# A change to a kernel

A Trainium2 kernel in raw Bass. Each change is traced through the code before it is run; then its result is given, and at the end why.

## The inputs

From the reference program:

~~~python
kernel_name = 'mk_adaln_d1_jaxref_r4_392f64'
~~~

The reference program's inputs, by name, type and shape:

~~~text
L0_attn_x: float32 [8, 512, 256]
L0_attn_gamma_h: float32 [256]
L0_attn_wq_h: float32 [256, 512]
L0_attn_wkv_h: float32 [256, 1024]
L0_attn_wo_h: float32 [512, 256]
L0_attn_ln_g: float32 [256]
L0_attn_ln_b: float32 [256]
L0_attn_wqkv_l: float32 [256, 1536]
L0_attn_wo_l: float32 [512, 256]
L0_attn_rt_q: float32 [256]
L0_attn_rt_kv: float32 [256]
L0_ffn_W_fc: float32 [1024, 256]
L0_ffn_W_proj: float32 [256, 1024]
L0_c: float32 [8, 256]
L0_wmod: float32 [256, 1536]
~~~

## The kernel

This version passes the check below. Parts that the changes do not touch are left out, as marked.

~~~python
from contextlib import ExitStack
import numpy as np
import concourse.bass as bass
from concourse import mybir
F32 = mybir.dt.float32
F32R = mybir.dt.float32r
BF16 = mybir.dt.bfloat16
I32 = mybir.dt.int32
ALU = mybir.AluOpType
ACT = mybir.ActivationFunctionType
AX = mybir.AxisListType
P = 128
B, N, D = 8, 512, 256
H, DH = 8, 64
INNER = H * DH
W = 64
SEL = 256
F = 4 * D
STEPS = 5
T = N // P
KD = D // P
PAIRS = H // 2
NW = N // W
FT = F // P
WF_HIGH = 3 * KD
LOW_PARTS = 3 * KD + 1
LIGHT = PAIRS * T
HEAVY = PAIRS * (SEL // P)
# ... lines 29 to 35 stand in the diff
    2: [("HT", 1), ("Q", 2)],
    3: [("HV", 1)],
    4: [("K", 2)],
    5: [("Q", 3)],
    6: [("K", 3)],
    7: [("HV", 0), ("Z3", 0), ("Z3", 1)],
    8: [("FC", 0), ("FC", 1)],
    9: [("HQ", 0), ("FC", 2), ("YA", 0)],
    10: [("FC", 3), ("YA", 1), ("SR", 0)],
    11: [("FC", 4), ("YA", 2)],
# ... lines 46 to 48 left out
    15: [("YA", 6), ("ZT", 0)],
    16: [("YA", 7), ("ZT", 1), ("RK", 1)],
# ... lines 51 to 60 left out
FIRST_WEIGHTS = [u for units in FIRST_UNITS.values() for u in units]
MLP_UNITS = ("HO", "Z3", "FC", "YA")
NEXT_UNITS = ("ZT", "SR", "RK", "NQ", "NK", "NV")
PROJECTED_AHEAD = [("NQ", 1), ("NK", 1), ("NV", 0), ("NV", 1), ("NV", 2)]
def slot_units(slot, first, last):
    units = [u for u in SLOT_UNITS[slot]
             if not (first and u[0] in MLP_UNITS) and not (last and u[0] in NEXT_UNITS)]
    return units + FIRST_UNITS.get(slot, []) if first else units
def iteration_units(first, last):
    return [u for s in range(SLOTS) for u in slot_units(s, first, last)]
SEGMENTS = {
    "setup": [("SC", 0), ("MB", 0), ("MC", 0)] + [("MR", i) for i in range(3)],
    "start": [("ZT", 0), ("ZT", 1), ("SR", 0), ("NQ", 0), ("NK", 0), ("RK", 0), ("NV", 0), ("SR", 1), ("NV", 1),
              ("NQ", 1), ("NV", 2), ("RK", 1), ("NK", 1)],
    "first": iteration_units(True, False),
# ... lines 76 to 104 left out
    bank, before = i % BANKS, i // BANKS
# ... lines 106 to 110 left out
        return bank, b * USES["loop"][bank] + (before - USES["loop"][bank])
    return bank, before
def chunk_tokens(segment, i):
    if segment == "tail":
        half, f = divmod(i, FT)
        return f, slice(half * N // 2, (half + 1) * N // 2)
    return i, slice(0, N)
def norm_tokens(segment, i):
    half, k = divmod(i, KD)
    tiles = half_tiles(half if segment == "tail" else None)
# ... lines 121 to 131 stand in the diff
                       w_fc, w_proj, c, wmod, out):
    with ExitStack() as ctx:
        def sb(name, shape, dt=F32):
            return ctx.enter_context(nc.sbuf_tensor(name, shape, dt))
        def sem(name):
            return ctx.enter_context(nc.semaphore(name))
        mod_rows = nc.dram_tensor("mod_rows", [B, 4 * D], F32, kind="Internal").ap()
        sorted_rows = [nc.dram_tensor(f"sorted_rows{r}", [N, D], F32, kind="Internal").ap() for r in range(2)]
        routed_out = nc.dram_tensor("routed_out", [N, D], F32, kind="Internal").ap()
        ident = sb("ident", [P, P])
# ... lines 142 to 154 left out
        wo_light = sb("wo_light", [P, PAIRS, D])
        wo_heavy = sb("wo_heavy", [P, PAIRS, D])
        xa = sb("xa", [P, T, D])
        h1 = sb("h1", [P, T, D])
        hn = sb("hn", [P, T, D])
        bn6 = sb("bn6", [P, 3, T, 6])
        mv = sb("mv", [P, 3, T, 2])
        veps = sb("veps", [P, 4, T])
        rstd = sb("rstd", [P, 4, T])
        musq = sb("musq", [P, T])
# ... lines 165 to 172 stand in the diff
        late = sb("late", [P, 1792])
        score_row = late[:, 0:512]
        greater = late[:, 512:1536].bitcast(BF16).rearrange("p (t n) -> p t n", t=T)
        tie = late[:, 1536:1792].bitcast(BF16).rearrange("p (t n) -> p t n", t=T)
        qT = sb("qT", [P, 2, N])
        kT = sb("kT", [P, 2, N])
        v = sb("v", [P, T, INNER])
        v_r = sb("v_r", [P, SEL // P, INNER])
        probs = sb("probs", [P, T + 1, 2 * SEL])
        probsT = sb("probsT", [P, 512])
        row_min = sb("row_min", [P, 3, 2])
        row_sum = sb("row_sum", [P, 3, 2])
        row_inv = sb("row_inv", [P, 3, 2])
        loT = sb("loT", [P, PAIRS, N])
# ... lines 187 to 189 left out
        qT_r = qT[:, :, :].rearrange("p a (c n) -> p (a c) n", c=2)
        kT_r = kT[:, :, :].rearrange("p a (c n) -> p (a c) n", c=2)
# ... lines 192 to 198 left out
        h2T = xT
        hT = [sb(f"hT{i}", [P, 2, KD, SEL], F32R) for i in range(2)]
        hid = sb("hid", [P, 3, N])
        hid_parts = [sb(f"hid_parts{i}", [P, 2, N], F32R) for i in range(2)]
# ... lines 203 to 207 left out
        raw_wmod = [loT[:, 0:3, :].rearrange("p t n -> p (t n)"), late[:, 0:1536]]
        raw_wqkv = [hid[:, :, :].rearrange("p t n -> p (t n)"),
                    probs[:, 0:3, :].rearrange("p a n -> p (a n)")]
        raw_wq = loT[:, 2:4, :]
        raw_wkv = [hid[:, 0:2, :].rearrange("p t n -> p (t n)"), v_r[:, :, :].rearrange("p t n -> p (t n)")]
        raw_wfc = [x2[:, :, :], spikes[:, :, :].rearrange("p a n -> p (a n)").rearrange("p (t d) -> p t d", t=T)]
        raw_wproj = [membrane[:, :, :].rearrange("p a n -> p (a n)"), lx[:, :, :].rearrange("p a n -> p (a n)")]
        silu = hn[0:B, 0:3, :]
        siluT = sb("siluT", [P, KD, B])
        silu_first = h1[:, 0, :].rearrange("p (k n) -> p k n", k=KD)
# ... lines 218 to 232 stand in the diff
        small_loaded = sem("small_loaded")
        c_loaded = sem("c_loaded")
        wmod_norm_loaded = sem("wmod_norm_loaded")
        wmod_rest_loaded = sem("wmod_rest_loaded")
        wqkv_loaded = sem("wqkv_loaded")
        wr_loaded = sem("wr_loaded")
        wmlp_loaded = sem("wmlp_loaded")
        wo_loaded = sem("wo_loaded")
        exp_c = sem("exp_c")
        setup_chain = sem("setup_chain")
# ... lines 243 to 247 left out
        scores_ready = sem("scores_ready")
        min_ready = sem("min_ready")
        exp_ready = sem("exp_ready")
# ... lines 251 to 253 left out
        pT_copied = sem("pT_copied")
        oT_ready = sem("oT_ready")
        oT_copied = sem("oT_copied")
# ... lines 257 to 309 left out
        def mlp_weight(part, unit):
            kind, i = unit
            if kind == "WF":
                return wfcT[part][:, i // 2, (i % 2) * 512:(i % 2 + 1) * 512]
            return wprojT[part][:, 2 * i:2 * i + 2, :].rearrange("p a n -> p (a n)")
# ... lines 315 to 318 left out
        def square_low(eng, segment, b, i):
            _, cols = chunk_tokens(segment, i)
            low, count = low_made_of(segment, b, i)
            squared, square = (hid_squared, hid_square[:, cols]) if low is hid_low else \
                (tail_squared, hid_square[:, N // 2:N])
            if segment == "tail" and i % 2 == 0:
                square = hid_square[:, 0:N // 2]
# ... lines 326 to 330 left out
            eng.tensor_tensor(square, hid_relu[:, i % 2, cols], hid_relu[:, i % 2, cols],
# ... lines 332 to 334 left out
            eng.tensor_tensor(hid_parts[1][:, i % 2, cols], square, hid_parts[0][:, i % 2, cols].bitcast(F32),
                              ALU.subtract).then_inc(low, 1)
        def final(eng, n, half):
# ... lines 338 to 343 left out
            eng.tensor_tensor(sp2, sp2, x2[:, 2 * half:2 * half + 2, :], ALU.add).then_inc(final_ready, 1)
        def seal_waits(eng):
            eng.sem_inc(waits_passed, 1)
        block = ctx.enter_context(nc.Block())
        @block.sync
        def _(sp):
# ... lines 350 to 353 left out
            load_wmod(slice(0, 2 * D), wmod_norm_loaded)
# ... lines 355 to 357 left out
            for i, a in enumerate((rt_q, rt_kv)):
                sp.dma_start(router[:, i, :], a.partition_broadcast(P)).then_inc(small_loaded, 16)
            load_wmod(slice(2 * D, 6 * D), wmod_rest_loaded)
            sp.dma_start(raw_wkv[1], wkv_h[P:2 * P, :]).then_inc(wr_loaded, 16)
            sp.wait_ge(zeros_made, 1)
            sp.dma_start(routed_out[0:SEL, :].rearrange("(p r) d -> p (r d)", p=P),
                         probs[:, T, :]).then_inc(zero_rows_stored, 16)
# ... lines 365 to 379 left out
            def mod_row(n, first, last):
                row = mod_rows[n:n + 1, first * D:last * D] if isinstance(n, int) else \
                    mod_rows[bass.ds(n, 1), first * D:last * D]
                return row.rearrange("a n -> (a n)").partition_broadcast(P)
            def batch(t, n):
                a = t[n:n + 1] if isinstance(n, int) else t[bass.ds(n, 1)]
                return a.rearrange("a (t p) d -> p (a t) d", p=P)
            def load_sorted(segment, n):
# ... lines 388 to 391 left out
                for r in range(2):
                    sp.dma_start(routed[:, r, :, :], sorted_rows[r][N - SEL:N, :].rearrange(
# ... lines 394 to 398 left out
            def store_ho(segment, b):
# ... lines 400 to 402 left out
                sp.dma_start(routed_out[N - SEL:N, :].rearrange("(t p) d -> p t d", p=P),
                             ho).then_inc(ho_stored, 16)
            def iteration(segment, b, first=False, last=False):
# ... lines 406 to 411 left out
                if not first:
# ... lines 413 to 416 left out
                if not first:
# ... lines 418 to 423 left out
                if not first:
# ... lines 425 to 427 left out
            iteration("first", 0, first=True)
# ... lines 429 to 438 left out
        def _(pool):
            pool.memset(ident[:, :], 0.0).then_inc(consts_made, 1)
# ... lines 441 to 444 left out
            pool.affine_select(out=ident[:, :], in_=ident[:, :], compare_op=ALU.not_equal, fill=1.0, base=0,
                               pattern=[[-1, P]], channel_multiplier=1).then_inc(consts_made, 1)
            pool.affine_select(out=later[:, :], in_=later[:, :], compare_op=ALU.is_gt, fill=0.0, base=0,
                               pattern=[[1, P]], channel_multiplier=-1).then_inc(consts_made, 1)
            pool.memset(veps[:, :, :], 1.0).then_inc(final_ready, 1)
            pool.memset(probs[:, T - 1:T + 1, :], 0.0).then_inc(zeros_made, 1)
            pool.wait_ge(consts_made, 6)
            pool.wait_ge(final_ready, 1)
            def rstd_of(i, chain, count, tiles=range(T)):
                ts = slice(tiles.start, tiles.stop)
                pool.tensor_scalar(veps[:, i, ts], mv[:, i, ts, 1], 1e-5, 1.0, ALU.add, ALU.mult).then_inc(chain, 1)
# ... lines 456 to 461 left out
            def rstd2(n):
# ... lines 463 to 467 left out
                pool.tensor_tensor(musq[:, :], musq[:, :], mv[:, 1, :, 1], ALU.add).then_inc(pool_chain, 1)
# ... lines 469 to 482 left out
            def scatter(segment, n, r, t):
                if t == 0:
                    wait_drained(pool, segment, n - 1, ("RK", r))
                    pool.wait_ge(hn_ready, n + 1)
                    if not (isinstance(n, int) and n == 0):
# ... lines 488 to 491 left out
            def save_rank(n):
                if not (isinstance(n, int) and n == 0):
# ... lines 494 to 503 left out
                for t in range(T):
                    there = tail_gathered if in_tail and t >= T // 2 else rows_gathered
                    pool.indirect_dma_start(out=gathered[:, t, :], out_offset=None, in_=routed_out,
                                            in_offset=bass.IndirectOffsetOnAxis(ap=rank_kept[:, t:t + 1], axis=0)
                                            ).then_inc(there, 16)
            def rstd3(n, half=None):
                count = n + 1 + (half or 0)
                pool.wait_ge(mv3_ready, count)
                seal_waits(pool)
                rstd_of(2, pool_chain3, count, half_tiles(half)).then_inc(rstd3_ready, 1)
# ... lines 514 to 521 stand in the diff
                pool.wait_ge(lx_loaded, 16 * b + 16)
                wait_drained(pool, segment, b, ("LO", t))
                pool.tensor_tensor(lx[:, t, :], lx[:, t, :], lg[:, t % 2, :], ALU.add).then_inc(lx_ready, 1)
            def unit(segment, b, u):
                kind, i = u
                if kind == "FC":
                    if segment != "tail" or i % 2 == 0:
                        square_low(pool, segment, b, i)
                elif kind == "ZT":
                    low_part(segment, b, i)
                elif kind == "LO":
                    add_x(segment, b, i)
            def iteration(segment, b, first=False, last=False):
                for s in range(SLOTS):
                    for u in slot_units(s, first, last):
                        unit(segment, b, u)
                    if not first:
# ... lines 539 to 557 left out
                if not first:
# ... lines 559 to 563 left out
            pool.memset(probs[:, 0, :], 0.0).then_inc(zeros_made, 1)
# ... lines 565 to 569 left out
            iteration("first", 0, first=True)
# ... lines 571 to 580 left out
        def _(act):
# ... lines 582 to 585 left out
            act.activation(silu[:, 1, :], silu[:, 0, :], ACT.Exp, scale=-1.0).then_inc(exp_c, 1)
            act.wait_ge(wqkv_loaded, 32)
            for k in range(KD):
                act.activation(wqkv[0][:, k, :], raw_wqkv[k], ACT.Copy).then_inc(high_made, 1)
# ... lines 590 to 593 left out
            def query(segment, b, unit):
                kind, i = unit
                ps, free = drain(segment, b, unit)
                dst = qT_r[:, 2 * i:2 * i + 2, :] if kind == "HQ" else qT[:, i % 2, :]
                src = ps[:, :].rearrange("p (a n) -> p a n", a=2) if kind == "HQ" else ps[:, :]
                act.activation(dst, src, ACT.Copy, scale=-SCALE).then_inc(free, 1)
            def unit(segment, b, u):
                kind, i = u
                if kind in ("Q", "NQ", "HQ"):
                    query(segment, b, u)
                elif kind in ("K", "NK"):
                    ps, free = drain(segment, b, u)
                    act.activation(kT[:, i % 2, :], ps[:, :], ACT.Copy).then_inc(free, 1)
                elif kind == "HK":
                    ps, free = drain(segment, b, u)
                    act.activation(kT_r[:, 2 * i:2 * i + 2, :], ps[:, :].rearrange("p (a n) -> p a n", a=2),
                                   ACT.Copy).then_inc(free, 1)
                elif kind == "ZT":
# ... lines 612 to 617 left out
                    act.activation(full[:, i, :], ps[:, :], ACT.Identity, bias=ln_cols[:, 1, i:i + 1],
                                   scale=ln_cols[:, 0, i:i + 1]).then_inc(free, 1)
                elif kind == "Z3":
# ... lines 621 to 627 left out
                    col = slice(n, n + 1) if isinstance(n, int) else bass.ds(n, 1)
                    k, _, cols = norm_tokens(segment, i)
                    act.activation(full[:, k, cols], ps[:, cols], ACT.Identity, bias=shift_b[:, k, col],
                                   scale=scale_b[:, k, col]).then_inc(free, 1)
                elif kind in ("WF", "WP"):
                    ps, _ = drain(segment, b, u)
                    act.activation(mlp_weight(0, u), ps[:, :], ACT.Copy).then_inc(high_made, 1)
                elif kind == "SR":
# ... lines 636 to 638 left out
                    act.activation(score_row, ps[:, :], ACT.Copy).then_inc(free, 1)
                elif kind == "HT":
                    ps, _ = drain(segment, b, u)
                    for k in range(KD):
                        ins = act.activation(hT[0][:, i, k, :], ps[:, k * SEL:(k + 1) * SEL], ACT.Identity,
                                             scale=gamma_cols[:, 1, k:k + 1])
                    ins.then_inc(hT_high, 1)
                elif kind == "FC":
# ... lines 647 to 652 left out
                    _, cols = chunk_tokens(segment, i)
                    act.activation(hid_relu[:, i % 2, cols], ps[:, cols], ACT.Relu).then_inc(free, 1)
                    wait_drained(act, segment, b, u)
                    if i >= 2 or segment == "tail" or segment == "last":
                        act.wait_ge(hid_used, n - 1)
                    act.activation(hid_parts[0][:, i % 2, cols], hid_relu[:, i % 2, cols],
                                   ACT.Square).then_inc(hid_high, 1)
            def routed_weights(k):
                act.wait_ge(wr_loaded, 48)
                act.activation(wq_r[0][:, k, :], raw_wq[:, k, :], ACT.Copy).then_inc(high_made, 1)
                act.activation(wkv_r[0][:, k, :], raw_wkv[k], ACT.Copy).then_inc(high_made, 1)
            def exp_step(n, s):
                act.wait_ge(min_ready, n + 1)
# ... lines 666 to 691 stand in the diff
                    if first and s in (1, 2):
                        routed_weights(s - 1)
                    if not (first and s == 0):
                        copy_pT(n - 1, (s - 1) % SLOTS)
                    if not (last and s + 2 >= SLOTS):
                        exp_step(n + 2, (s + 2) % SLOTS)
                    for u in slot_units(s, first, last):
                        unit(segment, b, u)
                    if not (last and s + 1 >= SLOTS):
                        normalize(n + 1, (s + 1) % SLOTS)
# ... lines 702 to 706 left out
            iteration("first", 0, first=True)
# ... lines 708 to 710 left out
            copy_pT(SLOTS * B - 1, SLOTS - 1)
# ... lines 712 to 714 left out
        def _(pe):
            def fill(segment, b, unit):
                bank, before = bank_use(segment, b, unit)
                if not (isinstance(before, int) and before == 0):
                    pe.wait_ge(drained[bank], before)
                return ps_unit[bank], filled[bank]
            def split_product(ps, w, w_cols, a, a_cols):
                n = 0
                for k in range(KD):
                    for wi, ai in ((0, 0), (0, 1), (1, 0)):
                        ins = pe.matmul(ps, w(wi, k, w_cols), a(ai, k, a_cols), start=(n == 0), stop=(n == 3 * KD - 1))
                        n += 1
                return ins
            def unit(segment, b, u):
# ... lines 729 to 732 left out
                if segment == "first" and u in (("HV", 0), ("HV", 1)):
                    pe.wait_ge(low_made, LOW_PARTS)
                if segment == "first" and u == ("WF", 0):
                    pe.wait_ge(wmlp_loaded, 64)
                ps, full_bank = fill(segment, b, u)
                if kind in ("Q", "K", "NQ", "NK"):
                    if u == ("NQ", 0):
                        pe.wait_ge(xT_high, 2 * b + 4)
                        pe.wait_ge(xT_low, 2 * b + 4)
                    c0 = (0 if kind in ("Q", "NQ") else INNER) + i * P
# ... lines 743 to 749 stand in the diff
                        pe.wait_ge(sorted_loaded, 32 * b + 32)
                    for k in range(KD):
                        for t in range(2):
                            ins = pe.transpose(ps[:, k * SEL + t * P:k * SEL + t * P + P],
                                               routed[:, i, t, k * P:k * P + P], ident[:, :])
                elif kind in ("HQ", "HK"):
                    r = 0 if kind == "HQ" else 1
                    if i == 0:
                        pe.wait_ge(hT_high, 2 * b + 1 + r)
                        if bank_use(segment, b, u)[0] != bank_use(segment, b, ("HT", r))[0]:
                            wait_drained(pe, segment, b, ("HT", r))
                    w = wq_r if kind == "HQ" else wkv_r
                    for j in range(2):
                        c0 = (2 * i + j) * P
                        ins = split_product(ps[:, j * SEL:(j + 1) * SEL], lambda p, k, cc: w[p][:, k, cc],
                                            slice(c0, c0 + P), lambda p, k, cc: hT[p][:, r, k, cc], slice(0, SEL))
                elif kind == "HV":
                    ins = split_product(ps[:, :], lambda p, k, cc: hT[p][:, 1, k, cc], slice(i * P, i * P + P),
                                        lambda p, k, cc: wkv_r[p][:, k, cc], slice(INNER, 2 * INNER))
                elif kind == "LO":
                    pe.wait_ge(oT_copied, SLOTS * b + LIGHT)
# ... lines 771 to 773 left out
                elif kind == "HO":
                    pe.wait_ge(oT_copied, SLOTS * b)
# ... lines 776 to 778 left out
                elif kind == "ZT":
                    pe.wait_ge(z_ready, b + 2)
                    for t in range(T):
                        ins = pe.transpose(ps[:, t * P:(t + 1) * P], xa[:, t, i * P:(i + 1) * P], ident[:, :])
                elif kind == "Z3":
                    k, tiles, _ = norm_tokens(segment, i)
                    pe.wait_ge(z3_ready, b + (i // KD if segment == "tail" else 0))
                    for t in tiles:
                        ins = pe.transpose(ps[:, t * P:(t + 1) * P], gathered[:, t, k * P:(k + 1) * P], ident[:, :])
                elif kind == "WF":
                    k, g = divmod(i, 2)
                    for t in range(4):
                        ins = pe.transpose(ps[:, t * P:(t + 1) * P], raw_wfc[g][:, t, k * P:(k + 1) * P], ident[:, :])
                elif kind == "WP":
                    for a in range(2):
                        for dt in range(KD):
                            f = 2 * i + a
                            ins = pe.transpose(ps[:, a * D + dt * P:a * D + (dt + 1) * P],
                                               raw_wproj[dt][:, f * P:(f + 1) * P], ident[:, :])
                elif kind == "SR":
                    pe.wait_ge(score_ready, 2 * b + 3 + i)
                    for t in range(T):
                        ins = pe.transpose(ps[:, t * P:(t + 1) * P], score[:, i, t:t + 1].to_broadcast([P, P]),
                                           ident[:, :])
# ... lines 803 to 809 left out
                elif kind == "FC":
# ... lines 811 to 816 left out
                    f, cols = chunk_tokens(segment, i)
                    ins = split_product(ps[:, cols], lambda p, k, cc: wfcT[p][:, k, cc], slice(f * P, f * P + P),
                                        lambda p, k, cc: h2T[p][:, k, cc], cols)
                ins.then_inc(full_bank, 1)
            def project(segment, b, i):
                n = FT * (b - 1) + i
                f, tokens = chunk_tokens(segment, i)
                if i == 0:
                    pe.wait_ge(y_free, 2 * b)
                pe.wait_ge(hid_high, n + 1)
                pe.wait_ge(*low_made_of(segment, b, i))
                for t in range(tokens.start // P, tokens.stop // P):
                    for j, (hi, wi) in enumerate(((0, 0), (0, 1), (1, 0))):
                        ins = pe.matmul(ps_y[t // 2][:, (t % 2) * D:(t % 2 + 1) * D],
                                        hid_parts[hi][:, i % 2, t * P:(t + 1) * P], wprojT[wi][:, f, :],
                                        start=(f == 0 and t % 2 == 0 and j == 0),
# ... lines 833 to 841 stand in the diff
                    p, m = divmod(s, T)
                    if s == 0:
# ... lines 844 to 894 stand in the diff
                    n = SLOTS * b + s
                    if not (last and s + 2 >= SLOTS):
                        scores(segment, b, n + 2, (s + 2) % SLOTS)
                    for u in slot_units(s, first, last):
                        unit(segment, b, u)
                    turn(n, s)
                    if not (first and s == 0):
                        attend(segment, b, n - 1, (s - 1) % SLOTS)
                if not last:
                    wait_drained(pe, segment, b, *PROJECTED_AHEAD)
# ... lines 905 to 907 left out
            for k in range(KD):
                ins = pe.transpose(ps[:, k * B:(k + 1) * B], silu[:, 2, k * P:(k + 1) * P], ident[0:B, 0:B])
# ... lines 910 to 937 left out
            iteration("first", 0, first=True)
# ... lines 939 to 941 left out
            attend("tail", B, SLOTS * B - 1, SLOTS - 1)
# ... lines 943 to 945 left out
        def _(dve):
# ... lines 947 to 960 left out
            def center(n):
                if isinstance(n, int) and n == 0:
# ... lines 963 to 966 left out
                for t in range(T):
                    ins = dve.scalar_tensor_tensor(out=xa[:, t, :], in0=xa[:, t, :], scalar=mv[:, 0, t, 0:1],
                                                   in1=mod_a[:, 0, :], op0=ALU.subtract, op1=ALU.mult)
                ins.then_inc(ln_chain, 1)
            def modulate(n):
                dve.wait_ge(ln_chain, 3 * n + 2)
                dve.wait_ge(rstd1_ready, n + 1)
                for t in range(T):
                    ins = dve.scalar_tensor_tensor(out=h1[:, t, :], in0=xa[:, t, :], scalar=rstd[:, 0, t:t + 1],
                                                   in1=mod_a[:, 1, :], op0=ALU.mult, op1=ALU.add)
# ... lines 977 to 987 left out
            def router_scores(n, r):
                if isinstance(n, int) and n == 0 and r == 0:
# ... lines 990 to 992 left out
                for t in range(T):
                    ins = dve.tensor_tensor_reduce(products[:, t, :], h1[:, t, :], router[:, r, :], 1.0, 0.0,
                                                   ALU.mult, ALU.add, score[:, r, t:t + 1])
                ins.then_inc(score_ready, 1)
            def second_norm(n):
                dve.wait_ge(mv2_ready, n + 1)
                dve.wait_ge(rstd2_ready, n + 1)
                for t in range(T):
                    ins = dve.tensor_scalar(xa[:, t, :], h1[:, t, :], mv[:, 1, t, 0:1], rstd[:, 1, t:t + 1],
                                            ALU.subtract, ALU.mult)
                ins.then_inc(z_ready, 1)
            def compare(segment, n, r, tiles=range(T)):
# ... lines 1005 to 1009 left out
                for j in tiles:
                    s = score[:, r, j:j + 1]
                    e = (j + 1) * P
                    dve.tensor_scalar(greater[:, j, 0:e], score_row[:, 0:e], s, None, ALU.is_gt)
                    if j < T - 1:
                        dve.tensor_scalar(greater[:, j, e:N], score_row[:, e:N], s, None, ALU.is_ge)
                    ins = dve.scalar_tensor_tensor(out=tie[:, j, :], in0=score_row[:, j * P:e], scalar=s,
                                                   in1=later[:, :], op0=ALU.is_equal, op1=ALU.mult)
                if tiles.stop == T:
                    ins.then_inc(compared, 1)
            def high_part(segment, b, unit):
                kind, i = unit
# ... lines 1022 to 1029 stand in the diff
                    dve.tensor_tensor(parts[1][:, k, cols], full[:, k, cols], parts[0][:, k, cols].bitcast(F32),
                                      ALU.subtract).then_inc(h2_low, 1)
            def add_rows(n, half=None):
                dve.wait_ge(lx_ready, T * n + T)
                if half is None:
                    dve.wait_ge(rows_gathered, 64 * n + 64)
                elif half == 0:
                    dve.wait_ge(rows_gathered, 64 * n + 32)
                else:
                    dve.wait_ge(tail_gathered, 32)
                dve.wait_ge(final_ready, 2 * n + 1)
                ts = slice(half_tiles(half).start, half_tiles(half).stop)
                dve.tensor_tensor(x2[:, ts, :], lx[:, ts, :], gathered[:, ts, :], ALU.add).then_inc(x2_ready, 1)
# ... lines 1043 to 1053 left out
            def third_norm(n, half=None):
# ... lines 1055 to 1057 left out
                for t in half_tiles(half):
                    ins = dve.tensor_scalar(gathered[:, t, :], x2[:, t, :], mv[:, 2, t, 0:1], rstd[:, 2, t:t + 1],
                                            ALU.subtract, ALU.mult)
                ins.then_inc(z3_ready, 1)
            def neuron(b, half, step, chunks=FT):
                n = b - 1
                done = 2 * (STEPS - 1) * n + (STEPS - 1) * half
                yh = ps_y[half][:, :]
                spk = spikes[:, half, :]
                if step == 1:
                    dve.wait_ge(hid_used, FT * n + chunks)
                    dve.wait_ge(out_stored, 32 * n + 16)
                    dve.tensor_scalar(spk, yh, THRESHOLDS[0], None, ALU.is_gt).then_inc(lif_chain, 1)
                    return
                dve.wait_ge(lif_chain, done + step - 1)
                dve.scalar_tensor_tensor(out=spk, in0=yh, scalar=THRESHOLDS[step - 1], in1=spk, op0=ALU.is_gt,
# ... lines 1074 to 1090 stand in the diff
                    ps, free = drain(segment, b, u)
                    dve.wait_ge(high_made, WF_HIGH + FIRST_WEIGHTS.index(u) + 1)
                    dve.tensor_tensor(mlp_weight(1, u), ps[:, :], mlp_weight(0, u).bitcast(F32),
                                      ALU.subtract).then_inc(free, 1)
                elif kind in ("V", "NV", "HV"):
                    if segment == "start":
                        dve.wait_ge(mod_stored, 32)
                    ps, free = drain(segment, b, u)
                    dve.tensor_copy(v_r[:, i, :] if kind == "HV" else v[:, i, :], ps[:, :]).then_inc(free, 1)
                elif kind == "HT":
                    ps, free = drain(segment, b, u)
                    dve.wait_ge(hT_high, 2 * b + i + 1)
                    for k in range(KD):
                        ins = dve.scalar_tensor_tensor(
                            out=hT[1][:, i, k, :], in0=ps[:, k * SEL:(k + 1) * SEL], scalar=gamma_cols[:, 1, k:k + 1],
                            in1=hT[0][:, i, k, :].bitcast(F32), op0=ALU.mult, op1=ALU.subtract)
# ... lines 1107 to 1121 left out
                elif kind in ("ZT", "Z3"):
                    high_part(segment, b, u)
            def routed_weights(k):
                dve.wait_ge(high_made, KD + 1 + 2 * k)
                dve.tensor_tensor(wq_r[1][:, k, :], raw_wq[:, k, :], wq_r[0][:, k, :].bitcast(F32),
                                  ALU.subtract).then_inc(low_made, 1)
                dve.wait_ge(high_made, KD + 2 + 2 * k)
                dve.tensor_tensor(wkv_r[1][:, k, :], raw_wkv[k], wkv_r[0][:, k, :].bitcast(F32),
                                  ALU.subtract).then_inc(low_made, 1)
            NEURON = {17: [(0, 1), (0, 2)], 18: [(0, 3), (0, 4), (0, 5)], 19: [(1, 1), (1, 2)],
                      20: [(1, 3), (1, 4), (1, 5)]}
            def stages(segment, b, s, first, last):
                if not first:
# ... lines 1135 to 1150 left out
                    if s == 9:
                        router_scores(b + 1, 1)
                    if s == 10:
                        second_norm(b + 1)
                    if s in (11, 12):
                        compare(segment, b + 1, 0, range(2 * (s - 11), 2 * (s - 10)))
                    if s in (14, 15):
                        compare(segment, b + 1, 1, range(2 * (s - 14), 2 * (s - 13)))
            def iteration(segment, b, first=False, last=False):
                for s in range(SLOTS):
# ... lines 1161 to 1172 stand in the diff
                        unit(segment, b, u)
                    stages(segment, b, s, first, last)
            step = [0]
            def link(ins):
# ... lines 1177 to 1184 stand in the diff
            dve.tensor_tensor(silu[:, 2, :], silu[:, 0, :], silu[:, 1, :], ALU.mult).then_inc(silu_ready, 1)
            dve.memset(marks[:, 1:2], 0.0).then_inc(y_free, 2)
            dve.memset(marks[:, 2:3], 0.0).then_inc(out_stored, 16)
            ps, free = drain("setup", 0, ("SC", 0))
            columns = ps[:, 0:KD * B].rearrange("p (k b) -> p k b", k=KD)
            dve.tensor_copy(silu_first, columns[:, :, 0:1].to_broadcast([P, KD, P]))
            dve.tensor_copy(siluT[:, :, :], columns).then_inc(free, 1)
            stats1(0)
            ps, free = drain("setup", 0, ("MB", 0))
            dve.tensor_copy(mod_a[:, 1, :], ps[:, 0:D])
            dve.tensor_scalar(mod_a[:, 0, :], ps[:, D:2 * D], 1.0, None, ALU.add).then_inc(free, 1)
# ... lines 1196 to 1200 left out
            cols = ps[:, 0:4 * B].rearrange("p (q b) -> p q b", q=4)
            dve.tensor_copy(shift_b[:, :, :], cols[:, 0:KD, :])
            dve.tensor_scalar(scale_b[:, :, :], cols[:, KD:2 * KD, :], 1.0, None, ALU.add).then_inc(free, 1)
            second_norm(0)
            for k in range(KD):
                dve.wait_ge(high_made, k + 1)
                dve.tensor_tensor(wqkv[1][:, k, :], raw_wqkv[k], wqkv[0][:, k, :].bitcast(F32),
                                  ALU.subtract).then_inc(low_made, 1)
# ... lines 1209 to 1211 left out
            dve.tensor_scalar(mod_norm[:, 0:D], ps[0:B, D:2 * D], 1.0, None, ALU.add).then_inc(free, 1)
# ... lines 1213 to 1216 left out
            high_part("start", -1, ("ZT", 0))
            high_part("start", -1, ("ZT", 1))
# ... lines 1219 to 1222 left out
            link(dve.scalar_tensor_tensor(out=mod_gate, in0=gates_sign, scalar=-1.0, in1=gates_abs,
                                          op0=ALU.add, op1=ALU.mult))
# ... lines 1225 to 1238 left out
            iteration("first", 0, first=True)
# ... lines 1240 to 1242 left out
            copy_out(SLOTS * B - 2, SLOTS - 2)
            copy_out(SLOTS * B - 1, SLOTS - 1)
# ... lines 1245 to 1269 left out
def kernel(**inputs):
# ... lines 1271 to 1280 left out
    args.append(nc.dram_tensor("out_x", (B, N, D), F32, kind="ExternalOutput").ap())
    adaln_block_kernel(nc, *args)
    return _run(nc, [arrays], core_ids=[0]).results[0]["out_x"]
~~~

## The check

Each version is built for the chip and then run in the instruction-level simulator with its race detector on. The run must end, and the outputs must be finite and agree with the reference within bounds. A version can fail by a data race, a semaphore race, a deadlock, NaN or inf, wrong values, a read of memory that it has not written, or a refusal by the build. The simulator fills memory that was never written with NaN and refuses most reads of bytes that still belong to an earlier tile. The race detector takes semaphore waits and drains, with what follows from them, as order. Queue order serves between TensorE's matmuls and transposes, except in the row-tile case below; on another engine it does not order a compute instruction's write after an earlier compute instruction's read, whatever the distance. It also counts as data races, when nothing orders them, two engines on one PSUM bank and 32-partition quadrant, reads included; two matmuls from different row tiles of one tiling mode into one bank and quadrant; and two Pool instructions in which different Q7 cores both read or both write the same 16 partitions, the cores being counted from each operand's start partition. A wait on an engine's compute instruction covers its earlier compute instructions. Most reads of SBUF or PSUM bytes last written under another tensor's name are refused, padding included.

## Change 1, to the kernel above

~~~diff
--- before.py
+++ after.py
@@ -29,7 +29,6 @@
 SLOTS = LIGHT + HEAVY
 SCALE = DH ** -0.5
 BANKS = 2
-MASKED = 3.0e38
 SLOT_UNITS = {
     0: [("HT", 0), ("V", 3)],
     1: [("HO", 0), ("HO", 1)],
@@ -121,11 +120,15 @@
     return k, tiles, slice(tiles.start * P, tiles.stop * P)
 def half_tiles(half):
     return range(T) if half is None else range(half * T // 2, (half + 1) * T // 2)
-def score_columns(s):
+def score_columns(s, part):
     if s >= LIGHT:
         return 0, SEL
     m = s % T
-    return (W if m == 0 else 0), (SEL - W if m == T - 1 else SEL)
+    return (W if m == 0 and part == 0 else 0), (2 * W if m == T - 1 and part == 1 else 3 * W)
+def probs_columns(s, part):
+    lo, hi = score_columns(s, part)
+    first = part * SEL if s >= LIGHT else (1 - part) * 3 * W
+    return slice(first + lo, first + hi)
 def probs_buffer(s):
     return s % T if s < LIGHT else (1, 2, T)[(s - LIGHT) % 3]
 def adaln_block_kernel(nc, x, gamma_h, wq_h, wkv_h, wo_h, ln_g, ln_b, wqkv_l, wo_l, rt_q, rt_kv,
@@ -165,8 +168,7 @@
         score = sb("score", [P, 2, T])
         marks = sb("marks", [P, 4])
         full = sb("full", [P, 2, N])
-        xT_ring = [sb(f"xT{i}", [P, KD, W + N], F32R) for i in range(2)]
-        xT = [t[:, :, W:W + N] for t in xT_ring]
+        xT = [sb(f"xT{i}", [P, KD, N], F32R) for i in range(2)]
         rank = sb("rank", [P, 2, T], I32)
         rank_kept = sb("rank_kept", [P, T], I32)
         mod_a = full[:, 0, :].rearrange("p (a d) -> p a d", a=2)
@@ -218,15 +220,15 @@
         mod_norm, mod_gate, gates, gates_abs = (v[0:B, i, :] for i in range(4))
         gates_sign = probsT[0:B, :]
         ps_scores = ctx.enter_context(nc.psum_tensor("ps_scores", [P, 2, 512], F32))
-        ps_pT = ctx.enter_context(nc.psum_tensor("ps_pT", [P, 512], F32))
-        ps_oT = ctx.enter_context(nc.psum_tensor("ps_oT", [P, 512], F32))
+        ps_turned = ctx.enter_context(nc.psum_tensor("ps_turned", [P, 2, 512], F32))
+        ps_pT = ps_turned[:, :, 0:SEL]
+        ps_oT = ps_turned[:, :, SEL:SEL + P]
         ps_y = [ctx.enter_context(nc.psum_tensor(f"ps_y{i}", [P, 512], F32)) for i in range(2)]
         ps_unit = [ctx.enter_context(nc.psum_tensor(f"ps_unit{i}", [P, 512], F32)) for i in range(BANKS)]
         filled = [sem(f"filled{i}") for i in range(BANKS)]
         drained = [sem(f"drained{i}") for i in range(BANKS)]
         consts_made = sem("consts_made")
         zeros_made = sem("zeros_made")
-        masks_made = sem("masks_made")
         zero_rows_stored = sem("zero_rows_stored")
         x_loaded = sem("x_loaded")
         mod_a_loaded = sem("mod_a_loaded")
@@ -514,8 +516,6 @@
             def low_part(segment, b, k):
                 wait_drained(pool, segment, b, ("ZT", k))
                 pool.wait_ge(xT_high, 2 * b + k + 3)
-                pool.tensor_tensor(xT_ring[1][:, k, 0:W], full[:, k, N - W:N], xT_ring[0][:, k, 0:W].bitcast(F32),
-                                   ALU.subtract)
                 pool.tensor_tensor(xT[1][:, k, :], full[:, k, :], xT[0][:, k, :].bitcast(F32),
                                    ALU.subtract).then_inc(xT_low, 1)
             def add_x(segment, b, t):
@@ -666,26 +666,30 @@
                 if isinstance(n, int) and n == 0:
                     act.wait_ge(zero_rows_stored, 16)
                     act.wait_ge(zeros_made, 2)
-                lo, hi = score_columns(s)
-                base = 0 if s < LIGHT else SEL
-                for h in range(2):
-                    ins = act.activation(probs[:, probs_buffer(s), h * SEL + lo:h * SEL + hi],
-                                         ps_scores[:, h, base + lo:base + hi], ACT.Exp,
-                                         bias=row_min[:, s % 3, h:h + 1], scale=-1.0,
-                                         accum_out=row_sum[:, s % 3, h:h + 1])
+                for part in range(2):
+                    lo, hi = score_columns(s, part)
+                    ins = act.activation(probs[:, probs_buffer(s), probs_columns(s, part)],
+                                         ps_scores[:, part, lo:hi], ACT.Exp,
+                                         bias=row_min[:, s % 3, part:part + 1], scale=-1.0,
+                                         accum_out=row_sum[:, s % 3, part:part + 1])
                 ins.then_inc(exp_ready, 1)
             def normalize(n, s):
                 act.wait_ge(inv_ready, n + 1)
-                lo, hi = score_columns(s)
-                for h in range(2):
-                    part = probs[:, probs_buffer(s), h * SEL + lo:h * SEL + hi]
-                    ins = act.activation(part, part, ACT.Identity, scale=row_inv[:, s % 3, h:h + 1])
+                for part in range(2):
+                    rows = probs[:, probs_buffer(s), probs_columns(s, part)]
+                    ins = act.activation(rows, rows, ACT.Identity, scale=row_inv[:, s % 3, part:part + 1])
                 ins.then_inc(probs_ready, 1)
             def copy_pT(n, s):
                 act.wait_ge(pT_ready, n + 1)
                 if not (isinstance(n, int) and n == 0):
                     act.wait_ge(oT_ready, n)
-                act.activation(probsT[:, :], ps_pT[:, :], ACT.Copy).then_inc(pT_copied, 1)
+                if s < LIGHT:
+                    act.activation(probsT[:, 0:6 * W].rearrange("p (i c n) -> p c i n", i=3, c=2),
+                                   ps_pT[:, :, 0:3 * W].rearrange("p c (i n) -> p c i n", i=3),
+                                   ACT.Copy).then_inc(pT_copied, 1)
+                else:
+                    act.activation(probsT[:, :].rearrange("p (c n) -> p c n", c=2), ps_pT,
+                                   ACT.Copy).then_inc(pT_copied, 1)
             def iteration(segment, b, first=False, last=False):
                 for s in range(SLOTS):
                     n = SLOTS * b + s
@@ -743,7 +747,7 @@
                     ins = split_product(ps[:, :], lambda p, k, cc: wqkv[p][:, k, cc], slice(c0, c0 + P),
                                         lambda p, k, cc: xT[p][:, k, cc], slice(0, N))
                 elif kind in ("V", "NV"):
-                    ins = split_product(ps[:, :], lambda p, k, cc: xT_ring[p][:, k, cc], slice(i * P, i * P + P),
+                    ins = split_product(ps[:, :], lambda p, k, cc: xT[p][:, k, cc], slice(i * P, i * P + P),
                                         lambda p, k, cc: wqkv[p][:, k, cc], slice(2 * INNER, 3 * INNER))
                 elif kind == "HT":
                     if i == 0:
@@ -833,9 +837,7 @@
                                         stop=(f == FT - 1 and t % 2 == 1 and j == 2))
                 ins.then_inc(hid_used, 1)
             def scores(segment, b, n, s):
-                if isinstance(n, int) and n == 0:
-                    pe.wait_ge(masks_made, 2)
-                else:
+                if n > 0:
                     pe.wait_ge(exp_ready, n)
                 heads = [slice(h * DH, (h + 1) * DH) for h in range(2)]
                 if s < LIGHT:
@@ -844,51 +846,67 @@
                         wait_drained(pe, segment, b, ("NQ", 0), ("NK", 0))
                     if m == 0 and p > 1:
                         wait_drained(pe, segment, b, ("Q", p), ("K", p))
-                    for w, h in ((0, 0), (1, 1), (1, 0), (0, 1)):
-                        lo = W if m == 0 or w == 1 else 0
-                        hi = SEL - W if m == T - 1 or w == 0 else SEL
-                        first_key, query = m * P - W + lo, m * P + w * W
-                        ins = pe.matmul(ps_scores[w * W:(w + 1) * W, h, lo:hi],
+                    for h, c in ((0, 0), (1, 1), (1, 0), (0, 1)):
+                        w = h ^ c
+                        lo, hi = score_columns(s, w)
+                        first_key, query = m * P + (w - 1) * W, m * P + w * W
+                        ins = pe.matmul(ps_scores[c * W:(c + 1) * W, w, lo:hi],
                                         qT[heads[h], p % 2, query:query + W],
-                                        kT[heads[h], p % 2, first_key:first_key + hi - lo], start=True, stop=True)
+                                        kT[heads[h], p % 2, first_key + lo:first_key + hi], start=True, stop=True)
                 else:
                     p, j = divmod(s - LIGHT, SEL // P)
                     if j == 0 and p % 2 == 0:
                         wait_drained(pe, segment, b, ("HQ", p // 2), ("HK", p // 2))
-                    for h in range(2):
-                        ins = pe.matmul(ps_scores[:, h, SEL:2 * SEL], qT_r[heads[h], p, j * P:(j + 1) * P],
-                                        kT_r[heads[h], p, :], start=True, stop=True)
+                    for h, c in ((0, 0), (1, 1), (1, 0), (0, 1)):
+                        query = j * P + c * W
+                        ins = pe.matmul(ps_scores[c * W:(c + 1) * W, h ^ c, 0:SEL],
+                                        qT_r[heads[h], p, query:query + W], kT_r[heads[h], p, :],
+                                        start=True, stop=True)
                 ins.then_inc(scores_ready, 1)
             def turn(n, s):
                 pe.wait_ge(probs_ready, n + 1)
-                if not (isinstance(n, int) and n == 0):
+                if n > 0:
                     pe.wait_ge(pT_copied, n)
-                for t in range(2):
-                    for h in range(2):
-                        ins = pe.transpose(ps_pT[:, (2 * t + h) * P:(2 * t + h + 1) * P],
-                                           probs[:, probs_buffer(s), h * SEL + t * P:h * SEL + (t + 1) * P],
-                                           ident[:, :])
+                if n > 1:
+                    pe.wait_ge(oT_copied, n - 1)
+                for i in range(3 if s < LIGHT else 4):
+                    for c in range(2):
+                        run = (i - 1) % 3 if s < LIGHT else i ^ 2 * c
+                        rows = slice(c * W, (c + 1) * W)
+                        ins = pe.transpose(ps_pT[:, c, i * W:(i + 1) * W],
+                                           probs[rows, probs_buffer(s), run * P:(run + 1) * P], ident[rows, rows])
                 ins.then_inc(pT_ready, 1)
             def attend(segment, b, n, s):
                 pe.wait_ge(pT_copied, n + 1)
-                if not (isinstance(n, int) and n == 0):
+                if n > 0:
                     pe.wait_ge(oT_copied, n)
+                halves = [slice(i * W, (i + 1) * W) for i in range(2)]
                 if s < LIGHT:
                     p, m = divmod(s, T)
-                    values = [v[:, (m + t) % T, :] for t in range(2)]
                     if p == 0 and m == 2:
                         wait_drained(pe, segment, b, ("V", 3))
+                    turned = probsT[:, 0:6 * W].rearrange("p (i c n) -> p i c n", i=3, c=2)
+                    cols = [slice(p * P + h * DH, p * P + (h + 1) * DH) for h in range(2)]
+                    for g, h in ((0, 0), (1, 1), (1, 0), (0, 1)):
+                        both = probsT[halves[g], h * W:h * W + 2 * (3 - 2 * h) * W].rearrange(
+                            "p (w n) -> p w n", w=2)[:, :, 0:W]
+                        ins = pe.matmul(ps_oT[halves[h], g, :], v[halves[g], m, cols[h]], both,
+                                        start=True, stop=m == (T - 1, 0)[g])
+                    for g, h in ((0, 0), (1, 1), (1, 0), (0, 1)):
+                        if m != (T - 1, 0)[g]:
+                            w = 1 - g
+                            ins = pe.matmul(ps_oT[halves[h], g, w * W:(w + 1) * W], v[halves[g], m + 1 - 2 * g, cols[h]],
+                                            turned[halves[g], 2, h ^ w, :], start=False, stop=True)
                 else:
                     p, _ = divmod(s - LIGHT, SEL // P)
-                    values = [v_r[:, t, :] for t in range(2)]
                     if s == LIGHT:
                         wait_drained(pe, segment, b, ("HV", 0), ("HV", 1))
-                for t in range(2):
-                    for h in range(2):
-                        c0 = p * P + h * DH
-                        ins = pe.matmul(ps_oT[h * DH:(h + 1) * DH, 0:P], values[t][:, c0:c0 + DH],
-                                        probsT[:, (2 * t + h) * P:(2 * t + h + 1) * P],
-                                        start=(t == 0), stop=(t == 1))
+                    turned = probsT[:, :].rearrange("p (c i n) -> p i c n", c=2, i=4)
+                    cols = [slice(p * P + h * DH, p * P + (h + 1) * DH) for h in range(2)]
+                    for t in range(2):
+                        for g, h in ((0, 0), (1, 1), (1, 0), (0, 1)):
+                            ins = pe.matmul(ps_oT[halves[h], g, :], v_r[halves[g], t, cols[h]],
+                                            turned[halves[g], 2 * h + t, :, :], start=(t == 0), stop=(t == 1))
                 ins.then_inc(oT_ready, 1)
             def iteration(segment, b, first=False, last=False):
                 for s in range(SLOTS):
@@ -1022,8 +1040,6 @@
                 n, highs, parts = (b + 1, xT_high, xT) if kind == "ZT" else (b - 1, h2_high, h2T)
                 k, _, cols = norm_tokens(segment, i)
                 wait_drained(dve, segment, b, unit)
-                if kind == "ZT":
-                    dve.tensor_copy(xT_ring[0][:, k, 0:W], full[:, k, N - W:N])
                 dve.tensor_copy(parts[0][:, k, cols], full[:, k, cols]).then_inc(highs, 1)
                 if kind == "Z3":
                     dve.wait_ge(highs, KD * n + i + 1)
@@ -1074,17 +1090,24 @@
                                          op1=ALU.add).then_inc(y_free if step == STEPS else lif_chain, 1)
             def minimum(n, s):
                 dve.wait_ge(scores_ready, n + 1)
-                lo, hi = score_columns(s)
-                base = 0 if s < LIGHT else SEL
-                dve.tensor_reduce(row_min[:, s % 3, :], ps_scores[:, :, base + lo:base + hi], AX.X,
-                                  ALU.min).then_inc(min_ready, 1)
+                (lo, hi), other = score_columns(s, 0), score_columns(s, 1)
+                if (lo, hi) == other:
+                    ins = dve.tensor_reduce(row_min[:, s % 3, :], ps_scores[:, :, lo:hi], AX.X, ALU.min)
+                else:
+                    dve.tensor_reduce(row_min[:, s % 3, 0:1], ps_scores[:, 0, lo:hi], AX.X, ALU.min)
+                    lo, hi = other
+                    ins = dve.tensor_reduce(row_min[:, s % 3, 1:2], ps_scores[:, 1, lo:hi], AX.X,
+                                            ALU.min)
+                ins.then_inc(min_ready, 1)
             def invert(n, s):
                 dve.wait_ge(exp_ready, n + 1)
                 dve.reciprocal(row_inv[:, s % 3, :], row_sum[:, s % 3, :]).then_inc(inv_ready, 1)
             def copy_out(n, s):
                 dve.wait_ge(oT_ready, n + 1)
+                dve.wait_ge(pT_copied, min(n + 2, SLOTS * B))
                 dst, (p, m) = (loT, divmod(s, T)) if s < LIGHT else (hoT, divmod(s - LIGHT, SEL // P))
-                dve.tensor_copy(dst[:, p, m * P:(m + 1) * P], ps_oT[:, 0:P]).then_inc(oT_copied, 1)
+                dve.tensor_reduce(dst[:, p, m * P:(m + 1) * P], ps_oT.rearrange("p g n -> p n g"), AX.X,
+                                  ALU.add).then_inc(oT_copied, 1)
             def unit(segment, b, u):
                 kind, i = u
                 if kind in ("WF", "WP"):
@@ -1161,12 +1184,12 @@
                     n = SLOTS * b + s
                     if first and s in (2, 3):
                         routed_weights(s - 2)
-                    if not (first and s < 2):
-                        copy_out(n - 2, (s - 2) % SLOTS)
                     if not (last and s + 1 >= SLOTS):
                         invert(n + 1, (s + 1) % SLOTS)
                     if not (last and s + 2 >= SLOTS):
                         minimum(n + 2, (s + 2) % SLOTS)
+                    if not (first and s < 2):
+                        copy_out(n - 2, (s - 2) % SLOTS)
                     if not last and s == 7:
                         stats2(b + 1)
                     for u in slot_units(s, first, last):
@@ -1177,8 +1200,6 @@
                 step[0] += 1
                 ins.then_inc(setup_chain, 1)
                 dve.wait_ge(setup_chain, step[0])
-            dve.memset(ps_scores[0:W, :, SEL - W:SEL], MASKED).then_inc(masks_made, 1)
-            dve.memset(ps_scores[W:P, :, 0:W], MASKED).then_inc(masks_made, 1)
             dve.wait_ge(exp_c, 1)
             link(dve.tensor_scalar(silu[:, 1, :], silu[:, 1, :], 1.0, None, ALU.add))
             link(dve.reciprocal(silu[:, 1, :], silu[:, 1, :]))
~~~

### Trace

1. The hunks in order.
 - Constants: `MASKED` goes.
 - `score_columns(s, part)` and the new `probs_columns`: column ranges per part.
 - `xT_ring` [P, KD, 576] becomes `xT` [P, KD, 512], F32R, twice.
 - PSUM: `ps_pT` and `ps_oT` become slices of `ps_turned` [P, 2, 512]. `masks_made` goes.
 - Pool `low_part`: the ring subtraction goes.
 - ACT: `exp_step`, `normalize` and `copy_pT` use new indices.
 - PE unit V/NV reads `xT`. `scores`, `turn` and `attend` are rewritten, with `n > 0` tests and a new wait on `oT_copied`.
 - DVE: the ring copy goes; `minimum` may split; `copy_out` gains a `pT_copied` wait, becomes a reduce over two banks and moves after `minimum`; the mask memsets go.

2. PSUM space: before 2+1+1+2+2 = 8 banks, after 2+2+2+2 = 8. `ps_turned[:, c, :]` is 512 fp32, exactly one bank. pT takes columns 0:256 and oT 256:384. It fits, and SBUF shrinks.

3. Light scores. For (h,c) = (0,0),(1,1),(1,0),(0,1), w = 0,0,1,1. Each writes `ps_scores[c*W:(c+1)*W, w, lo:hi]` from row tile h.
 - Do two row tiles meet in one bank and quadrant? Bank 0 has row tile 0 in the lower half and 1 in the upper; bank 1 has the reverse. Heavy uses bank `h ^ c`, the same map. No meeting.
 - Keys at m=0, w=0: first_key -64, lo 64, so from 0. At m=3, w=1: first_key 384, hi 128, so up to 512. In bounds.

4. Does any reader touch unwritten score columns now that the masks are gone? `minimum` at m=0 reads 64:192 of bank 0 and 0:192 of bank 1 separately; m=3 reads 0:192 and 0:128; m=1,2 and heavy take the joint form. `exp_step` uses the same ranges. Every column read is written for both c. The single `then_inc` follows the second reduce and covers the first. Order over the bank is scores, `min_ready`, `exp_ready`, next scores. Only scores(0) has no wait there, and `wait_draind` for NQ/NK is what it needs for its operands (the name in the code is `wait_drained`).

5. `probs` columns. Light part 1 sits at 0:192, part 0 at 192:384. At m=0, 192:256 stays unwritten; at m=3, 128:192 does. Is that memory defined? m=0 uses buffer 0 and m=3 buffer 3; heavy uses buffers 1, 2 and 4 only. Buffer 0 is zeroed by `pool.memset(probs[:, 0, :], 0.0)` and buffer 3 by the memset of `T - 1:T + 1`, with `act.wait_ge(zeros_made, 2)` before the first exp. Buffers 1 and 2 are written over all 384 columns before being read. Closed.

6. `turn`, light: i = 0,1,2 gives run 2,0,1. Run 2 is part 0 in-tile keys, run 0 part 1 in-tile keys; run 1 has part 1's next block on partitions 0:64 and part 0's previous block on 64:128. Input rows c, identity `ident[rows, rows]`, output bank c: row tile c always writes bank c. Heavy: run = i ^ (2c), so i = 2h+t gives part h^c, matching the scores.

7. `copy_pT` light puts element (c,i,n) at i*128 + c*64 + n, shapes [128,2,3,64] on both sides. `both` for h=0 starts at 0 with step 192 (i=0,c=0 and i=1,c=1); for h=1 starts at 64 with step 64 (i=0,c=1 and i=1,c=0). This is c = h^w, i = w. The boundary matmul uses tile m+1 for g=0, w=1 and m-1 for g=1, w=0, skipped at m=3 and m=0. Heavy reads `turned[.., 2*h+t, :, :]` with keys t, g. The values agree with the window.
 The moving operand is [64,2,64] against an output [64,128]: 128 elements each. The Trainium skill does not say that the two must have equal rank.

8. Accumulation bits. The skill's PSUM page says `first_mm` clears a bank over the quadrants written. Group (g,h) owns bank g, quadrants 2h and 2h+1, so the four starts clear disjoint regions. The start=False matmuls follow with no transpose between. Row tile g stays in bank g, which also matches the transposes.

9. pT and oT now share banks among PE, ACT and DVE. Suspicion: can two engines overlap?
 - `turn(n)` waits `pT_copied >= n` and `oT_copied >= n-1`: copy_pT(n-1) and copy_out(n-2) are done.
 - `attend(n-1)` follows in the queue. `copy_pT(n)` waits `pT_ready >= n+1` and `oT_ready >= n`, so both PE writers are done.
 - `copy_out(n-1)` waits `pT_copied >= n+1`, so after copy_pT(n).
 - `turn(n+1)` waits `pT_copied >= n+1` and `oT_copied >= n`.
 The chain is PE, ACT, DVE, PE. First trip: turn(0), copy_pT(0), turn(1), attend(0), copy_pT(1), copy_out(0) at `pT_copied` 2, turn(2) at `oT_copied` 1. Last trip: copy_out(191) waits min(193,192) = 192, which copy_pT(191) gives. No overlap.

10. Deadlock? PE slot n: scores(n+2), units, turn(n). Turn(n) needs copy_out(n-2) in DVE slot n, after invert(n+1) and minimum(n+2). Minimum needs scores(n+2), earlier in PE slot n; this is why `copy_out` could move behind it. Its `pT_copied >= n` is copy_pT(n-1), first in ACT slot n, needing turn(n-1) and attend(n-2) from PE slot n-1. HO at slot 1 waits `oT_copied >= 24b`: copy_out(24b-1) in DVE slot 1, needing scores(24b+3), queued before HO, and copy_pT(24b) at ACT slot 1. Tail: copy_out(190) needs copy_pT(191), which needs attend(190); attend(191) then follows. No cycle.

11. `v` is now unshifted. Light m=2 reads tiles 1 to 3, so the V3 wait at `p == 0 and m == 2` is early enough. Is `v` overwritten too soon? NV needs ZT 1, listed in slot 16, and its matmuls likely come later on PE than attend of s=15. Then PE's in-order matmuls close it.

12. `copy_out` has one PSUM input through a reduce over g, fp32 into `loT`; the definition of `hoT` is left out. Row scratch: minimum(n+2) overwrites `row_min` of n-1 after invert(n+1), which waited for exp(n+1). Closed.

13. `if n > 0` and `min(n + 2, SLOTS * B)` assume a comparable n. `bass.ds(n, 1)` elsewhere suggests that the middle iterations may have a runtime b. The loop lines are left out, and how a runtime value compares is not shown. This stays an open risk of a refused build or of a wait for 192 inside the loop. With plain numbers both are right.

14. Weighing: no printed line yields a race, a stale read or a wrong index. The riskiest access is DVE's `copy_out` read of the banks shared with ACT and PE, closed by `dve.wait_ge(pT_copied, min(n + 2, SLOTS * B))` and by `turn`'s `pe.wait_ge(oT_copied, n - 1)`. The residual doubt is step 13. The forecast is a pass.

Verdict before the run: it passes the check (chance of passing: 69 in 100).

### Result

The version passed the check. It also gave the right result on a Trainium2 chip.

## Why change 1 passed

A near version failed with a data race:

~~~text
PsumBankConflict: PSUM bank conflict (core 0): DVE READ(ps_scores) and the earlier PE WRITE(ps_scores) both use PSUM bank 0, partitions 0-31, and nothing orders them: the earlier instruction is PE instruction #121 and engine DVE is only synchronized with PE instructions through #120.
Prior Instruction I-4278 :  PE Matmult out=[dt.float32@ps_scores_set+256:[[1024, 64], [1, 192]]] in=[dt.float32@kT_set+64:[[1024, 64], [1, 192]], dt.float32@qT_set+128:[[1024, 64], [1, 64]]] start_tensor_calc=True stop_tensor_calc=True tile_size=(64, 64) tile_position=(0, 0) 
[cut]
~~~

From that version to this one (the hunks that bear on the fault; 6 others are left out):

~~~diff
--- before.py
+++ after.py
@@ -130,6 +130,4 @@
     first = part * SEL if s >= LIGHT else (1 - part) * 3 * W
     return slice(first + lo, first + hi)
-def score_base(n):
-    return n % 2 * SEL
 def probs_buffer(s):
     return s % T if s < LIGHT else (1, 2, T)[(s - LIGHT) % 3]
@@ -669,9 +667,8 @@
                     act.wait_ge(zero_rows_stored, 16)
                     act.wait_ge(zeros_made, 2)
-                base = score_base(n)
                 for part in range(2):
                     lo, hi = score_columns(s, part)
                     ins = act.activation(probs[:, probs_buffer(s), probs_columns(s, part)],
-                                         ps_scores[:, part, base + lo:base + hi], ACT.Exp,
+                                         ps_scores[:, part, lo:hi], ACT.Exp,
                                          bias=row_min[:, s % 3, part:part + 1], scale=-1.0,
                                          accum_out=row_sum[:, s % 3, part:part + 1])
@@ -841,7 +838,6 @@
                 ins.then_inc(hid_used, 1)
             def scores(segment, b, n, s):
-                if n > 1:
-                    pe.wait_ge(exp_ready, n - 1)
-                base = score_base(n)
+                if n > 0:
+                    pe.wait_ge(exp_ready, n)
                 heads = [slice(h * DH, (h + 1) * DH) for h in range(2)]
                 if s < LIGHT:
@@ -855,5 +851,5 @@
                         lo, hi = score_columns(s, w)
                         first_key, query = m * P + (w - 1) * W, m * P + w * W
-                        ins = pe.matmul(ps_scores[c * W:(c + 1) * W, w, base + lo:base + hi],
+                        ins = pe.matmul(ps_scores[c * W:(c + 1) * W, w, lo:hi],
                                         qT[heads[h], p % 2, query:query + W],
                                         kT[heads[h], p % 2, first_key + lo:first_key + hi], start=True, stop=True)
@@ -870,9 +866,11 @@
             def turn(n, s):
                 pe.wait_ge(probs_ready, n + 1)
-                if not (isinstance(n, int) and n == 0):
+                if n > 0:
                     pe.wait_ge(pT_copied, n)
-                runs = (2, 0, 1) if s < LIGHT else range(4)
-                for i, run in enumerate(runs):
+                if n > 1:
+                    pe.wait_ge(oT_copied, n - 1)
+                for i in range(3 if s < LIGHT else 4):
                     for c in range(2):
+                        run = (i - 1) % 3 if s < LIGHT else i ^ 2 * c
                         rows = slice(c * W, (c + 1) * W)
                         ins = pe.transpose(ps_pT[:, c, i * W:(i + 1) * W],
@@ -1094,12 +1091,11 @@
             def minimum(n, s):
                 dve.wait_ge(scores_ready, n + 1)
-                base = score_base(n)
                 (lo, hi), other = score_columns(s, 0), score_columns(s, 1)
                 if (lo, hi) == other:
-                    ins = dve.tensor_reduce(row_min[:, s % 3, :], ps_scores[:, :, base + lo:base + hi], AX.X, ALU.min)
+                    ins = dve.tensor_reduce(row_min[:, s % 3, :], ps_scores[:, :, lo:hi], AX.X, ALU.min)
                 else:
-                    dve.tensor_reduce(row_min[:, s % 3, 0:1], ps_scores[:, 0, base + lo:base + hi], AX.X, ALU.min)
+                    dve.tensor_reduce(row_min[:, s % 3, 0:1], ps_scores[:, 0, lo:hi], AX.X, ALU.min)
                     lo, hi = other
-                    ins = dve.tensor_reduce(row_min[:, s % 3, 1:2], ps_scores[:, 1, base + lo:base + hi], AX.X,
+                    ins = dve.tensor_reduce(row_min[:, s % 3, 1:2], ps_scores[:, 1, lo:hi], AX.X,
                                             ALU.min)
                 ins.then_inc(min_ready, 1)
@@ -1109,6 +1105,7 @@
             def copy_out(n, s):
                 dve.wait_ge(oT_ready, n + 1)
+                dve.wait_ge(pT_copied, min(n + 2, SLOTS * B))
                 dst, (p, m) = (loT, divmod(s, T)) if s < LIGHT else (hoT, divmod(s - LIGHT, SEL // P))
-                dve.tensor_reduce(dst[:, p, m * P:(m + 1) * P], ps_oT[n % 2].rearrange("p g n -> p n g"), AX.X,
+                dve.tensor_reduce(dst[:, p, m * P:(m + 1) * P], ps_oT.rearrange("p g n -> p n g"), AX.X,
                                   ALU.add).then_inc(oT_copied, 1)
             def unit(segment, b, u):
~~~

The easiest break is on `ps_scores`: PE writes it, while DVE (`minimum`) and ACT (`exp_step`) read the same two banks. `if n > 0: pe.wait_ge(exp_ready, n)` keeps it right. `scores(n)` starts only after exp(n-1), which itself waited on `min_ready`, so both readers have finished.

The near version alternated column halves through `score_base(n)` and waited `exp_ready >= n - 1` only for n > 1, so `scores(1)` had no such wait. The message's write starts at +256 and is 192 columns wide, with `kT` at +64 and `qT` at +128. That is the first matmul of `scores(1)`: m=1, c=0, w=0, base 256. DVE had synchronized only through #120, and the matmul is #121. The read is likely `minimum(0)`, at columns 64:192 of bank 0.

The columns are disjoint, but the bank and quadrant are shared. The message applies that rule, and the Trainium skill's PSUM page states it: guard by bank × quadrant, not by address.

The `ps_turned` banks are kept apart likewise by `pe.wait_ge(oT_copied, n - 1)` in `turn` and `dve.wait_ge(pT_copied, min(n + 2, SLOTS * B))` in `copy_out`. The near version lacked both; the printed message reports no conflict there.

The trace in hindsight. The forecast was right. Step 4 decided it for `ps_scores`, with the order scores, `min_ready`, `exp_ready`, next scores. Step 9 did the same for `ps_turned`; recounted, its chain holds, including the end at min(193, 192) = 192. Step 3's row-tile map and step 8's four disjoint regions also recount correctly. The result settles the doubt of step 13 over comparing n, and that of step 7 over operand rank. Step 11 rested partly on left-out lines: the slots of the NV units are not printed. Step 12 left the definition of `hoT` open for the same reason.

To carry over. When PSUM scratch is split or shared by columns within a bank, check that the accesses of any two engines to that bank and quadrant are ordered by waits or drains, with what follows from them, from the first trip on; disjoint columns do not separate two engines.
